# A change to a kernel

A Trainium2 kernel in raw Bass for eight cores. Each change is traced through the code before it is run; then its result is given, and at the end why.

## The inputs

From the reference program:

~~~python
kernel_name = 'mk_recurrent_d1_jaxref_4096_d52e67'
def setup_inputs(seed: int = 0):
    np.random.seed(seed)
    _w = jnp.asarray
    def _L0_attn_setup():
        import jax, jax.numpy as jnp
        import numpy as np
        NUM_HEADS = 32
        NUM_KV_HEADS = 8
        HEAD_DIM = 128
        N_REP = NUM_HEADS // NUM_KV_HEADS
        ROPE_BASE = 10000.0
        NEG_INF = -3.4e+38
        def _rotate_half(x):
            x1, x2 = jnp.split(x, 2, axis=-1)
            return jnp.concatenate((-x2, x1), axis=-1)
        def _rope_cos_sin(B, S, dtype):
            inv_freq = 1.0 / ROPE_BASE ** (jnp.arange(0, HEAD_DIM, 2, dtype=jnp.float32) / HEAD_DIM)
            pos = jnp.arange(S, dtype=jnp.float32)[None, :]
            freqs = pos[..., None] * inv_freq[None, None, :]
            emb = jnp.concatenate((freqs, freqs), axis=-1)
            return (jnp.cos(emb).astype(dtype), jnp.sin(emb).astype(dtype))
        key = jax.random.key(seed)
        ks = jax.random.split(key, 5)
        B, S, D = (1, 2048, 4096)
        KV = NUM_KV_HEADS * HEAD_DIM
        scale = 0.02
        return {'hidden_states': jax.random.normal(ks[0], (B, S, D), dtype=jnp.float32), 'Wq': jax.random.normal(ks[1], (D, D), dtype=jnp.float32) * scale, 'Wk': jax.random.normal(ks[2], (D, KV), dtype=jnp.float32) * scale, 'Wv': jax.random.normal(ks[3], (D, KV), dtype=jnp.float32) * scale, 'Wo': jax.random.normal(ks[4], (D, D), dtype=jnp.float32) * scale}
    _L0_attn_in = _L0_attn_setup()
    def _L0_ffn_setup():
        import jax, jax.numpy as jnp
        import numpy as np
        ALPHA = 32
        R = 16
        SCALING = ALPHA / R
        key = jax.random.key(seed)
        k1, k2, k3, k4 = jax.random.split(key, 4)
        B_, S, D = (4, 2048, 4096)
        H, r, O = (8, R, 4096)
        x = jax.random.normal(k1, (B_, S, D), dtype=jnp.float32)
        A = jax.random.normal(k2, (H, r, D), dtype=jnp.float32) * 0.02
        Bm = jax.random.normal(k3, (H, O, r), dtype=jnp.float32) * 0.02
        Wr = jax.random.normal(k4, (H, D), dtype=jnp.float32) * 0.02
        br = jnp.zeros((H,), dtype=jnp.float32)
        return {'x': x, 'A': A, 'B': Bm, 'Wr': Wr, 'br': br}
    _L0_ffn_in = _L0_ffn_setup()
    _d = {
        "L0_attn_hidden_states": _L0_attn_in["hidden_states"],
        "L0_attn_Wq": _L0_attn_in["Wq"],
        "L0_attn_Wk": _L0_attn_in["Wk"],
        "L0_attn_Wv": _L0_attn_in["Wv"],
        "L0_attn_Wo": _L0_attn_in["Wo"],
        "L0_ffn_A": _L0_ffn_in["A"],
        "L0_ffn_B": _L0_ffn_in["B"],
        "L0_ffn_Wr": _L0_ffn_in["Wr"],
        "L0_ffn_br": _L0_ffn_in["br"],
    }
    _x0 = _d["L0_attn_hidden_states"]
    _d["L0_attn_hidden_states"] = jax.random.normal(jax.random.fold_in(jax.random.key(seed), 1), (4, 4096, 4096), dtype=_x0.dtype)
    del _x0
    return _d
~~~

## The kernel

This version passes the check below. Parts that the changes do not touch are left out, as marked.

~~~python
import math
from contextlib import ExitStack
import numpy as np
import ml_dtypes
import concourse.bass as bass
import concourse.mybir as mybir
from concourse.bass_utils import run_bass_kernel_spmd
F32 = mybir.dt.float32
BF16 = mybir.dt.bfloat16
AF = mybir.ActivationFunctionType
ALU = mybir.AluOpType
AX = mybir.AxisListType
BF = ml_dtypes.bfloat16
S = 4096
D = 4096
HD = 128
NKV = 8
NH = 32
TW = 512
NTB = S // TW
NCD = D // 128
NSLOT = 4
NQ = NSLOT * TW
KVD = NKV * HD
EPS = 1e-5
ISQ = 1.0 / math.sqrt(HD)
CONST_VALS = (EPS, 0.5, -0.5, -1.0, ISQ, 16.0, 1.0)
NPAIR = 2
NSEG = NPAIR * NKV
def job_tiles(s, c):
    tb = s if c < 2 else 7 - s
    rest = list(range(4 * tb))
# ... lines 33 to 48 left out
for _seg in range(NSEG):
    for _sl in range(2):
        _seq = slot_steps(_seg // NKV, _sl)
        _k0 = len(STEP)
        _last = {_c: _k0 + max(i for i, (c, _) in enumerate(_seq) if c == _c) for _c in range(4)}
        _num = {c: len(JOBS) + i for i, c in enumerate(sorted(range(4), key=lambda c: _last[c]))}
        for _c in sorted(range(4), key=lambda c: _last[c]):
            JOBS.append((_seg, _sl, _c, job_tiles(2 * (_seg // NKV) + _sl, _c)))
            STEPS_OF.append([_k0 + i for i, (c, _) in enumerate(_seq) if c == _c])
        STEP += [(_num[c], t) for c, t in _seq]
NSTEP = len(STEP)
# ... lines 60 to 87 left out
FILL = [[] for _ in range(NSTEP)]
CHAIN_END = {}
for _seg in range(NSEG - 1):
    _k = _seg * SEGSTEPS + (28 if _seg % NKV == NKV - 1 else 0)
    for _i in range(8):
# ... lines 93 to 97 left out
        for _n in _counts:
            FILL[_k].append((8 * (_seg + 1) + _i, _c0, _c0 + _n))
# ... lines 100 to 102 left out
NORM = {}
for _k, _q in CHAIN_END.items():
    _at = [k for k in range(_k + 3, _k + (5 if _q % 8 == 7 else 8))
           if not any(d in DENOM for d in (k - 1, k, k + 1))]
    NORM[_at[0] if _at else _k + 3] = _q
OCH = ([(n, s) for n in range(4) for s in range(2)] + [(n, s) for n in range(4) for s in (2, 3)]
       + [(n, s) for n in range(4, NCD) for s in range(4)])
# ... lines 110 to 126 stand in the diff
    cosq = din("cosq", [HD, NQ], BF16)
    sinq = din("sinq", [HD, NQ], BF16)
    Wq = din("Wq", [NH, 128, NCD * 128])
    Wk = din("Wk", [NKV, 128, NCD * 128])
    Wv = din("Wv", [2, 128, NCD * 512])
    Wo = din("Wo", [NCD, 128, NH * 128])
    Wr = din("Wr", [128, NCD * 8])
    br = din("br", [128, NKV])
    Al = din("Al", [128, NCD * 128])
    Bml = din("Bml", [128, D])
    E8 = din("E8", [NKV, 128], BF16)
    masks = din("masks", [2, 128, 1024], BF16)
    ones_sq = din("ones_sq", [128, 128], BF16)
    ident_bf = din("ident_bf", [128, 128], BF16)
    ident_f = din("ident_f", [128, 8], F32)
    constv = din("constv", [128, 12], F32)
    yqT = nc.dram_tensor("yqT", [D, NQ], F32, kind="ExternalOutput").ap()
    kfs = nc.dram_tensor("kfs", [NKV, 128, S], BF16, kind="Internal").ap()
    vts = nc.dram_tensor("vts", [NKV, 128, S], BF16, kind="Internal").ap()
    xnd = nc.dram_tensor("xnd", [NTB, 128, NCD * 256], BF16, kind="Internal").ap()
    aod = nc.dram_tensor("aod", [NSLOT, 128, NH * TW], BF16, kind="Internal").ap()
    with ExitStack() as ctx:
        en = ctx.enter_context
        def sb(name, shape, dt):
            return en(nc.sbuf_tensor(name, shape, dt))
        def sem(name):
            return en(nc.semaphore(name))
        R1 = sb("R1", [128, 65536], BF16)
        XB = [sb(f"XB{i}", [128, NCD * TW], BF16) for i in range(2)]
# ... lines 156 to 164 left out
        ring = [XB[0][:, i * 4096:(i + 1) * 4096] for i in range(4)]
        X1 = XB[1]
        acc = X1[:, 0:2048].bitcast(F32)
        accb = X1[:, 2048:3072]
        aost = [X1[:, 3072 + i * 2048:3072 + (i + 1) * 2048] for i in range(2)]
        qraw = [X1[:, 7168 + i * 1024:7168 + (i + 1) * 1024].bitcast(F32) for i in range(2)]
        low_sb = [X1[:, 9216 + i * 512:9216 + (i + 1) * 512] for i in range(4)]
        a_sb = bm_sb = X1[:, 11264:15360]
        xr = [X1[:, i * 1024:(i + 1) * 1024].bitcast(F32) for i in range(3)]
        xr.append(X1[:, 15360:16384].bitcast(F32))
        gateb = qraw
        sfm_sb = X1[0:8, 7168:8192]
        scb_sb = [X1[:, 8192 + i * 512:8192 + (i + 1) * 512] for i in range(2)]
        t1 = sb("t1", [128, TW], F32)
        t2 = sb("t2", [128, TW], F32)
        lg_sb = [t1[0:8, :], t2[0:8, :]]
        stq = sb("stq", [128, 2 * TW], BF16)
        stsq = [stq[:, 0:TW], stq[:, TW:2 * TW]]
        m_sb, r_sb = stsq
        ko = sb("ko", [128, 2 * TW], BF16)
        kout = [ko[:, 0:TW], ko[:, TW:2 * TW]]
        sqb = kout
        csb = sb("csb", [128, 2 * TW], BF16)
        cosb, sinb = csb[:, 0:TW], csb[:, TW:2 * TW]
        rb = [stq[:].bitcast(F32), csb[:].bitcast(F32)]
        vst = sb("vst", [128, 4 * TW], BF16)
        cosq_sb, sinq_sb = vst[:, 0:1024], vst[:, 1024:2048]
        wrt = sb("wrt", [128, NCD * 8], BF16)
# ... lines 193 to 199 stand in the diff
        kmx = sb("kmx", [128, NKV], F32)
        qn8 = sb("qn8", [128, 8], F32)
        bnd = sb("bnd", [128, 1], F32)
        negB = [sb(f"negB{i}", [128, 1], F32) for i in range(2)]
        lgt = X1[:, 15360:15488].bitcast(F32)
        et = X1[:, 15488:15616].bitcast(F32)
        rmax8 = X1[:, 15616:15632].bitcast(F32)
# ... lines 207 to 212 stand in the diff
              en(nc.psum_tensor("pv1", [128, 512], F32))]
        Qb = en(nc.psum_tensor("qbank", [128, 512], F32))
        Mb = en(nc.psum_tensor("mbank", [128, 512], F32))
        qbf = Qb[:].bitcast(BF16)
        half = (pS[0][:, 0:512], pS[0][:, 512:1024], pS[1][:, 0:512], pS[1][:, 512:1024])
        ld_const = sem("ld_const")
        ld_x = [[sem(f"ld_x{b}{h}") for h in range(4)] for b in range(2)]
        ld_cs = sem("ld_cs")
        ld_wk = [sem(f"ld_wk{g}") for g in range(NKV)]
# ... lines 222 to 227 stand in the diff
        ld_csq = sem("ld_csq")
        ld_mask = sem("ld_mask")
        ld_k = [sem(f"ld_k{i}") for i in range(2)]
        ld_v = [sem(f"ld_v{i}") for i in range(2)]
        ld_ao = [sem(f"ld_ao{i}") for i in range(4)]
        ld_xr = [sem(f"ld_xr{i}") for i in range(4)]
        st_k = [sem(f"st_k{i}") for i in range(2)]
        st_v = sem("st_v")
# ... lines 236 to 240 left out
        pe_kn = sem("pe_kn")
# ... lines 242 to 255 left out
        act_ln = sem("act_ln")
        act_rstd = sem("act_rstd")
        act_ksq = sem("act_ksq")
# ... lines 259 to 274 left out
        dv_sub = sem("dv_sub")
        dv_xn = sem("dv_xn")
        dv_kt = sem("dv_kt")
        dv_k = sem("dv_k")
        dv_kn = sem("dv_kn")
# ... lines 280 to 294 left out
        dv_rcp = sem("dv_rcp")
        dv_sct = sem("dv_sct")
        dv_sfm = sem("dv_sfm")
        dv_low = sem("dv_low")
        dv_sg = sem("dv_sg")
        dv_y = sem("dv_y")
# ... lines 301 to 307 stand in the diff
            return row.rearrange("p (h t) -> p h t", h=2).unsqueeze(2).to_broadcast([128, 2, 8, 256])
        def two(x):
            return x.rearrange("p (h t) -> p h t", h=2)
        def gate_bank(p):
            return Pv[BANK[STEP[p * NKV * SEGSTEPS][0]]]
        def den_bank(j):
            return (Qb, Mb)[j % 2] if on_pe(j) else Mb
        def sync_prog(e):
            e.dma_start(out=cvt[:], in_=constv).then_inc(ld_const, 16)
# ... lines 317 to 323 stand in the diff
                    e.wait_ge(dv_k, tb * NKV)
                e.dma_start(out=cosb, in_=cosk[:, tb * TW:(tb + 1) * TW]).then_inc(ld_cs, 16)
                e.dma_start(out=sinb, in_=sink[:, tb * TW:(tb + 1) * TW]).then_inc(ld_cs, 16)
            def store_k(tb):
                for g in range(NKV):
                    i = tb * NKV + g
                    e.wait_ge(dv_k, i + 1)
                    e.dma_start(out=kfs[g][:, tb * TW:(tb + 1) * TW], in_=kout[i % 2]).then_inc(st_k[i % 2], 16)
            def store_v(tb):
                for hf in range(2):
                    e.wait_ge(act_ve, tb * 8 + 4 * (hf + 1))
                    e.dma_start(out=vts[4 * hf:4 * hf + 4, :, tb * TW:(tb + 1) * TW].rearrange("g p t -> p g t"),
                                in_=vst[:].rearrange("p (g t) -> p g t", g=4)).then_inc(st_v, 16)
# ... lines 337 to 358 left out
            for tb in range(NTB):
                store_k(tb)
                if tb + 1 < NTB:
                    load_cs(tb + 1)
                else:
                    e.wait_ge(pe_k, NTB * NKV)
                    for b in range(2):
                        e.wait_ge(st_xn[b], 16 * 4)
                    load_xn(0)
                store_v(tb)
            e.wait_ge(st_v, 16 * 16)
            for b in range(2):
# ... lines 371 to 376 stand in the diff
            for seg in range(NSEG):
                if seg + 1 < NSEG:
                    load_kv(seg + 1)
                store_ao(seg, 0)
                if seg == NKV - 2:
                    e.wait_ge(pe_q, 8 * NKV)
# ... lines 383 to 392 left out
            def load_xres(i):
# ... lines 394 to 396 left out
                e.dma_start(out=xr[i % 4], in_=xqt[s][:, n * TW:(n + 1) * TW]).then_inc(ld_xr[i % 4], 16)
# ... lines 398 to 414 left out
        def pool_prog(e):
            def load_x(tb):
# ... lines 417 to 420 left out
                dst = XB[b][:].rearrange("p (h c) -> p h c", h=2)
                src = xTt[tb].rearrange("p (h c) -> p h c", h=2)
                for i in range(4):
                    e.dma_start(out=dst[:, :, i * 2048:(i + 1) * 2048],
                                in_=src[:, :, i * 2048:(i + 1) * 2048]).then_inc(ld_x[b][i], 16)
            load_x(0)
            for g in range(NKV):
                e.dma_start(out=wk_sb[g], in_=Wk[g]).then_inc(ld_wk[g], 16)
            for h in range(2):
                if h:
                    load_x(1)
                for i in range(2):
# ... lines 433 to 440 stand in the diff
                e.dma_start(out=ring[i], in_=Wq[i]).then_inc(ld_ring[i], 16)
            e.wait_ge(pe_v, 8 * NTB)
            e.wait_ge(st_xn[1], 16 * 4)
            e.dma_start(out=a_sb, in_=Al).then_inc(ld_a, 16)
            for i in range(4, 2 * NH):
                e.wait_ge(pe_q, 2 * (i - 4) + 2)
# ... lines 447 to 456 left out
        def vector_prog(e):
            e.wait_ge(ld_const, NCONST)
            def stats(n):
                xb = XB[n % 2]
                e.wait_ge(pe_sq, NCD * (n + 1))
                e.tensor_scalar_mul(t2[:], Pv[0][:], 1.0 / D).then_inc(dv_mt, 1)
                e.wait_ge(dv_mt, n + 1)
                e.tensor_mul(t1[:], t2[:], t2[:]).then_inc(dv_msq, 1)
                e.tensor_copy(m_sb, t2[:]).then_inc(dv_m, 1)
                e.wait_ge(dv_msq, n + 1)
                e.scalar_tensor_tensor(t1[:], Pv[1][:], 1.0 / D, t1[:], ALU.mult, ALU.subtract).then_inc(dv_var, 1)
                e.wait_ge(dv_m, n + 1)
                for i in range(4):
                    x4 = xb[:].rearrange("p (h c t) -> p h c t", h=2, c=NCD)[:, :, 8 * i:8 * (i + 1), :]
                    e.tensor_tensor(x4, x4, spread(m_sb), ALU.subtract).then_inc(dv_sub, 1)
                    if i == 0:
# ... lines 473 to 481 stand in the diff
                    K = half[i % 2]
                    e.wait_ge(pe_k, i + 1)
                    if g == 0:
# ... lines 485 to 504 stand in the diff
            def rope_mul(q):
                sl = q % 2
                r = qraw[q % 2]
                cs, sn = cosq_sb[:, sl * TW:(sl + 1) * TW], sinq_sb[:, sl * TW:(sl + 1) * TW]
                e.wait_ge(act_qe, q + 1)
                if q % (8 * NKV) == 0:
# ... lines 511 to 513 left out
                e.tensor_mul(t1[:], r, cs).then_inc(dv_qt, 1)
                e.tensor_mul(t2[0:64, :], r[64:128, :], sn[64:128, :]).then_inc(dv_qt, 1)
                e.tensor_mul(t2[64:128, :], r[0:64, :], sn[0:64, :]).then_inc(dv_qt, 1)
            def rope_add(q):
# ... lines 518 to 522 left out
                e.tensor_add(dst, t1[:].rearrange("p (c t) -> p c t", c=4),
                             t2[:].rearrange("p (c t) -> p c t", c=4)).then_inc(dv_q, 1)
            def qmax(q):
# ... lines 526 to 528 left out
                e.reduce_max(qn8[:, q % 8:q % 8 + 1], Mb[:], axis=AX.X).then_inc(dv_qn, 1)
            def bound(seg):
                e.wait_ge(dv_qn, 8 * (seg + 1))
                if seg == 0:
                    e.wait_ge(dv_kmx, 1)
                if seg:
                    e.wait_ge(dv_nb, seg)
                e.reduce_max(bnd[:], qn8[:], axis=AX.X).then_inc(dv_qm, 1)
                e.wait_ge(dv_qm, seg + 1)
                e.tensor_mul(bnd[:], bnd[:], kmx[:, seg % NKV:seg % NKV + 1]).then_inc(dv_qk, 1)
            def neg_bound(seg):
                e.wait_ge(act_bnd, seg + 1)
                if seg >= 2:
                    e.wait_ge(act_e, (seg - 1) * SEGSTEPS)
                e.tensor_scalar_mul(negB[seg % 2][:], bnd[:], -ISQ).then_inc(dv_nb, 1)
            def gate(p):
                e.wait_ge(pe_lgt, p + 1)
                e.tensor_copy(lgt, Qb[:, 0:64]).then_inc(dv_lgt, 1)
                l3 = lgt.rearrange("p (j h) -> p j h", j=8)
                e.wait_ge(dv_lgt, p + 1)
                e.tensor_tensor(l3, l3, br_b[:].unsqueeze(1).to_broadcast([128, 8, NKV]), ALU.add).then_inc(dv_lgb, 1)
                e.wait_ge(dv_lgb, p + 1)
                e.reduce_max(rmax8, l3, axis=AX.X).then_inc(dv_rmax, 1)
                e.wait_ge(dv_rmax, p + 1)
                e.tensor_tensor(l3, l3, rmax8.unsqueeze(2).to_broadcast([128, 8, NKV]),
                                ALU.subtract).then_inc(dv_lgm, 1)
                e3 = et.rearrange("p (j h) -> p j h", j=8)
                e.wait_ge(act_rexp, p + 1)
                e.reduce_sum(esum8, e3, axis=AX.X).then_inc(dv_esum, 1)
# ... lines 558 to 560 left out
                e.tensor_tensor(sct.rearrange("p (j h) -> p j h", j=8), e3,
                                rcp8.unsqueeze(2).to_broadcast([128, 8, NKV]), ALU.mult).then_inc(dv_sct, 1)
                e.wait_ge(pe_sct, p + 1)
                e.tensor_copy(sfm_sb, qbf[0:8, 0:1024]).then_inc(dv_sfm, 1)
                for sl in range(2):
                    e.wait_ge(pe_low, 2 * p + sl + 1)
                    e.wait_ge(act_scb, 2 * p + sl + 1)
                    e.tensor_tensor(low_sb[2 * p + sl], (gate_bank(p), Mb)[sl][:], scb_sb[sl], ALU.mult).then_inc(dv_low, 1)
            for i in range(2):
                e.wait_ge(st_k[i], 16 * 32)
            e.wait_ge(pe_v, 8 * NTB)
# ... lines 572 to 577 left out
            bound(0)
            neg_bound(0)
            for k in range(NSTEP):
# ... lines 581 to 585 left out
                if t == mask_step(j):
                    if k < 2:
                        e.wait_ge(ld_mask, 32)
                    e.tensor_tensor(P, P, mask_sb[c % 2], ALU.mult).then_inc(dv_mask, 1)
# ... lines 590 to 605 left out
                if k in FINISH:
                    finish_job(e, FINISH[k])
                if k - 3 in CHAIN_END:
                    rope_mul(CHAIN_END[k - 3])
                if k - 1 in NORM:
                    qmax(NORM[k - 1])
                if k - 4 in CHAIN_END:
# ... lines 613 to 620 stand in the diff
            for i in range(NO):
                n, s = OCH[i]
                tt = (t1, t2)[i % 2]
                e.wait_ge(pe_o, i + 1)
                e.wait_ge(act_gate, i + 1)
                if i >= 2:
                    e.wait_ge(dv_y, i - 1)
                e.tensor_tensor(tt[:], half[i % 4], gateb[i % 2], ALU.mult).then_inc(dv_sg, 1)
# ... lines 629 to 631 left out
        def finish_job(e, j):
# ... lines 633 to 638 left out
            e.tensor_tensor(dst, Pv[BANK[j]][:].rearrange("p (h t) -> p h t", h=4),
                            rb[j % 2].rearrange("p (h t) -> p h t", h=4), ALU.mult).then_inc(dv_ao, 1)
        def scalar_prog(e):
            e.wait_ge(ld_const, NCONST)
            def square(n, c):
                b = n % 2
                k = n * NCD + c
                if c % 8 == 0:
                    e.wait_ge(ld_x[b][c // 8], 16 * (n // 2 + 1))
                if n and c == 0:
                    e.wait_ge(dv_xn, 4 * n)
                    e.wait_ge(pe_kn, NKV * n)
                if k >= 2:
                    e.wait_ge(pe_sq, k - 1)
                e.activation(two(stsq[c % 2]), fchunk(XB[b][:], c), AF.Square).then_inc(act_sq, 1)
            def rstd(n):
                e.wait_ge(dv_var, n + 1)
# ... lines 656 to 661 stand in the diff
                for g in range(NKV):
                    i = tb * NKV + g
                    e.wait_ge(dv_k, i + 1)
                    if i >= 2:
                        e.wait_ge(pe_kn, i - 1)
                    e.activation(stsq[i % 2], kout[i % 2], AF.Square).then_inc(act_ksq, 1)
            def value(tb, j):
                v = tb * 8 + j
                e.wait_ge(pe_v, v + 1)
                if j % 4 == 0 and v:
                    e.wait_ge(st_v, 16 * (v // 4))
# ... lines 673 to 689 stand in the diff
            keys(0)
            for j in range(4):
                value(0, j)
            for c in range(NCD):
                square(1, c)
            rstd(1)
            for j in range(4, 8):
                value(0, j)
            for tb in range(1, NTB):
                keys(tb)
                values(tb)
            def evac(q):
                src = half[q % 4] if q < 8 else Qb[:]
# ... lines 703 to 711 left out
            def bound(seg):
                e.wait_ge(dv_qk, seg + 1)
                e.activation(bnd[:], bnd[:], AF.Ln).then_inc(act_bln, 1)
                e.wait_ge(act_bln, seg + 1)
                e.activation(bnd[:], bnd[:], AF.Exp, scale=0.5).then_inc(act_bnd, 1)
            def recip(j):
# ... lines 718 to 720 left out
                e.activation(rb[j % 2], den_bank(j)[:], AF.Ln).then_inc(act_dln, 1)
                e.wait_ge(act_dln, j + 1)
                e.activation(rb[j % 2], rb[j % 2], AF.Exp, scale=-1.0).then_inc(act_drc, 1)
            def gate(p):
                for sl in range(2):
                    e.wait_ge(pe_lg, 2 * p + sl + 1)
                    e.activation(lg_sb[sl], (Qb, Mb)[sl][0:8, :], AF.Copy).then_inc(act_lg, 1)
                e.wait_ge(dv_lgm, p + 1)
                e.activation(et, lgt, AF.Exp).then_inc(act_rexp, 1)
                for sl in range(2):
                    e.wait_ge(pe_scb, 2 * p + sl + 1)
                    e.activation(scb_sb[sl], Qb[:], AF.Copy).then_inc(act_scb, 1)
            e.wait_ge(pe_v, 8 * NTB)
            for b in range(2):
                e.wait_ge(st_k[b], 16 * 32)
            for q in range(8):
                evac(q)
            bound(0)
            for k in range(NSTEP):
# ... lines 740 to 747 left out
                        e.wait_ge(pe_den, STEP[k - NB][0] + 1)
                    elif not on_pe(STEP[k - NB][0]):
                        e.wait_ge(dv_acc, acc_reader(k - NB))
                e.activation(PP[k % NB], pS[k % 2][:], AF.Exp, bias=negB[seg % 2][:, 0:1],
                             scale=ISQ).then_inc(act_e, 1)
                if k - 2 in CHAIN_END:
# ... lines 754 to 761 stand in the diff
            for i in range(NO):
                e.wait_ge(pe_gate, i + 1)
                if i >= 2:
                    e.wait_ge(dv_sg, i - 1)
                e.activation(gateb[i % 2], (Qb, Mb)[i % 2][:], AF.Silu, scale=16.0).then_inc(act_gate, 1)
        def tensor_prog(e):
            e.wait_ge(ld_const, NCONST)
            def stats(n, c):
                b = n % 2
                if c % 8 == 0:
# ... lines 772 to 777 stand in the diff
                e.matmul(Pv[1][:], onec[:], stsq[c % 2], start=(c == 0),
# ... lines 779 to 787 stand in the diff
                    for h in range(4):
                        e.wait_ge(ld_x[tb % 2][h], 16 * (tb // 2 + 1))
                if tb == 0:
                    e.wait_ge(ld_wk[g], 16)
                if i >= 2:
                    e.wait_ge(dv_kt, 3 * (i - 1))
                for c in range(NCD):
                    if g == 0 and c % 8 == 0:
                        e.wait_ge(dv_xn, 4 * tb + c // 8 + 1)
                    m = e.matmul(two(half[i % 2]), wk_sb[g][:, c * 128:(c + 1) * 128],
                                 fchunk(XB[tb % 2][:], c), start=(c == 0), stop=(c == NCD - 1))
                m.then_inc(pe_k, 1)
            def keys(tb):
                for g in range(NKV):
                    i = tb * NKV + g
                    key(i)
                    if g > 1:
# ... lines 805 to 813 stand in the diff
                    if tb == 0 and c % 16 == 0:
                        e.wait_ge(ld_wv[hf][c // 16], 16)
                    m = e.matmul(half[2 + v % 2], XB[tb % 2][:, t0 + c * 256:t0 + c * 256 + 128],
                                 wv_sb[hf][:, c * 512:(c + 1) * 512], start=(c == 0), stop=(c == NCD - 1))
                    if c == NCD - 1:
# ... lines 819 to 826 stand in the diff
            for j in range(4):
                value(0, j)
            for c in range(NCD):
                stats(1, c)
            for j in range(4, 8):
                value(0, j)
            for tb in range(1, NTB):
# ... lines 834 to 836 left out
            def qpiece(q, c0, c1):
                seg, hl, sl = q // 8, (q % 8) // 2, q % 2
                i = seg * 4 + hl
                dst = half[q % 4] if q < 8 else Qb[:]
                if c0 == 0:
                    e.wait_ge(ld_ring[i % 4], 16 * (i // 4 + 1))
                    if q % 8 < 2 and (seg % NKV == 0):
                        e.wait_ge(ld_xn[sl], 32 * (seg // NKV + 1))
                    if q >= 8:
                        e.wait_ge(act_qe, q)
                    elif q >= 4:
                        e.wait_ge(act_qe, q - 3)
                for c in range(c0, c1):
                    m = e.matmul(two(dst), ring[i % 4][:, c * 128:(c + 1) * 128],
                                 fchunk(XN[sl], c), start=(c == 0), stop=(c == NCD - 1))
                if c1 == NCD:
                    m.then_inc(pe_q, 1)
            def qnorm(q, dens):
# ... lines 855 to 859 left out
                e.matmul(Mb[:], onec[:], sqb[q % 2], start=True, stop=True).then_inc(pe_qn, 1)
# ... lines 861 to 876 left out
            def weighted(k):
                j, t = STEP[k]
                seg, sl, c, tiles = JOBS[j]
                n = job_len(j)
                if k % SEGSTEPS == 0:
                    e.wait_ge(ld_v[seg % 2], 16 * (seg // 2 + 1))
                if t == 0:
                    if BANK_BEFORE[j] is not None:
                        e.wait_ge(dv_ao, BANK_BEFORE[j] + 1)
                    if k % (NKV * SEGSTEPS) == 0:
                        e.wait_ge(dv_low, 2 * (seg // NKV) + 1)
                if t == mask_step(j):
                    e.wait_ge(dv_mask, MASKS[k])
                else:
                    e.wait_ge(act_e, k + 1)
                if on_pe(j):
                    sums(k)
                for i in range(2):
                    kt = tiles[2 * t + i]
                    m = e.matmul(Pv[BANK[j]][:], vb[seg % 2][:, kt * 128:(kt + 1) * 128],
                                 PP[k % NB][:, i * 512:(i + 1) * 512],
                                 start=(t == 0 and i == 0), stop=(t == n - 1 and i == 1))
                m.then_inc(pe_pv, 1)
            def sums(k):
# ... lines 901 to 910 left out
                for i in range(2):
                    m = e.matmul(den_bank(j)[:], onec[:], PP[k % NB][:, i * 512:(i + 1) * 512],
# ... lines 913 to 915 left out
            def denom(j, norms):
# ... lines 917 to 928 left out
                for i in range(2):
                    m = e.matmul(Mb[:], onec[:], src[:, i * 512:(i + 1) * 512], start=(i == 0), stop=(i == 1))
                m.then_inc(pe_den, 1)
            def gate(p):
# ... lines 933 to 937 left out
                for sl in range(2):
                    for c in range(NCD):
                        m = e.matmul(two((Qb, Mb)[sl][0:8, :]), wrt[:, c * 8:(c + 1) * 8],
# ... lines 941 to 950 left out
                for i in range(8):
                    m = e.transpose(Qb[:, i * 8:(i + 1) * 8], lg_sb[i // 4][:, (i % 4) * 128:(i % 4 + 1) * 128],
                                    idf[0:8, 0:8])
                m.then_inc(pe_lgt, 1)
                for c in range(NCD):
                    m = e.matmul(two(Mb[:]), a_sb[:, c * 128:(c + 1) * 128], fchunk(XN[1], c),
                                 start=(c == 0), stop=(c == NCD - 1))
                m.then_inc(pe_low, 1)
                e.wait_ge(dv_sct, p + 1)
                for i in range(8):
                    m = e.transpose(qbf[0:8, i * 128:(i + 1) * 128], sct[:, i * 8:(i + 1) * 8], idb[:])
                m.then_inc(pe_sct, 1)
                e.wait_ge(dv_sfm, p + 1)
# ... lines 964 to 974 stand in the diff
                if q:
                    qnorm(q - 1, 0)
            qnorm(7, 0)
            scores(0)
            scores(1)
            norms = 8
            dens = 0
            for k in range(NSTEP):
                j, t = STEP[k]
                if k % (NKV * SEGSTEPS) == 0:
# ... lines 985 to 999 stand in the diff
                    e.wait_ge(ld_bm, 16)
                    e.wait_ge(dv_low, 4)
                    e.wait_ge(act_dln, len(JOBS))
                    e.wait_ge(act_e, NSTEP)
                if i >= 2:
                    e.wait_ge(act_gate, i - 1)
                e.matmul((Qb, Mb)[i % 2][:], bm_sb[:, n * 128:(n + 1) * 128], low_sb[s],
# ... lines 1007 to 1021 left out
def _cos_sin_tables():
# ... lines 1023 to 1025 left out
    emb = np.concatenate([fr, fr], axis=1)
# ... lines 1027 to 1038 left out
def make_in_maps(x, Wq_, Wk_, Wv_, Wo_, A_, B_, Wr_, br_):
# ... lines 1040 to 1045 left out
    def tiled(w):
        w = np.asarray(w, np.float32)
        return np.ascontiguousarray(
            w.reshape(NCD, 128, w.shape[1] // 128, 128).transpose(2, 1, 0, 3)).reshape(-1, 128, NCD * 128)
    def blocked(rows):
        n = rows.shape[0] // TW
        return np.ascontiguousarray(
            rows.reshape(n, TW, NCD, 128).transpose(0, 3, 2, 1)).reshape(n, 128, NCD * TW)
    def halved(rows):
        n = rows.shape[0] // TW
        return np.ascontiguousarray(
            rows.reshape(n, 2, 256, NCD, 128).transpose(0, 4, 1, 3, 2)).reshape(n, 128, NCD * TW)
    Al = tiled(np.asarray(A_, np.float32).reshape(128, D).T)[0]
    Bml = np.ascontiguousarray(
        np.asarray(B_, np.float32).transpose(0, 2, 1).reshape(128, D))
    Wvh = np.ascontiguousarray(
        np.asarray(Wv_, np.float32).reshape(NCD, 128, 2, 512).transpose(2, 1, 0, 3)).reshape(2, 128, NCD * 512)
    Wrt = np.ascontiguousarray(
        np.asarray(Wr_, np.float32).reshape(NKV, NCD, 128).transpose(2, 1, 0)).reshape(128, NCD * 8)
    shared = {
# ... lines 1066 to 1070 left out
        "br": np.tile(np.asarray(br_, np.float32).reshape(1, NKV), (128, 1)),
        "Al": Al, "Bml": Bml,
        "E8": E8m.astype(BF),
        "ones_sq": np.ones((128, 128), np.float32).astype(BF),
        "ident_bf": np.eye(128, dtype=np.float32).astype(BF),
        "ident_f": np.eye(128, dtype=np.float32)[:, 0:8].copy(),
# ... lines 1077 to 1080 left out
    for c in range(8):
        b, sub = c // 2, c % 2
        xb = x[b]
        ktok = np.concatenate([block_tokens(sub, tb) for tb in range(NTB)])
        qtok = np.concatenate([slot_tokens(sub, s) for s in range(NSLOT)])
        mk = np.zeros((2, 128, 2, 4, 128), np.float32)
        for ab in range(2):
# ... lines 1088 to 1094 stand in the diff
                  "sinq": np.ascontiguousarray(sinS[:, qtok]).astype(BF),
                  "masks": mk.reshape(2, 128, 1024).astype(BF)})
        in_maps.append(m)
    return in_maps
def kernel(L0_attn_hidden_states, L0_attn_Wq, L0_attn_Wk, L0_attn_Wv, L0_attn_Wo,
           L0_ffn_A, L0_ffn_B, L0_ffn_Wr, L0_ffn_br):
    x = np.asarray(L0_attn_hidden_states, dtype=np.float32)
# ... lines 1102 to 1105 left out
    res = run_bass_kernel_spmd(nc, in_maps, core_ids=list(range(8)))
    out = np.empty((B, S, D), dtype=np.float32)
# ... lines 1108 to 1113 left out
~~~

## The check

Each version is built for the chip and then run in the instruction-level simulator with its race detector on. The run must end, and the outputs must be finite and agree with the reference within bounds. A version can fail by a data race, a semaphore race, a deadlock, NaN or inf, wrong values, a read of memory that it has not written, or a refusal by the build. The simulator fills memory that was never written with NaN and refuses most reads of bytes that still belong to an earlier tile. The race detector takes semaphore waits and drains, with what follows from them, as order. Queue order serves between TensorE's matmuls and transposes, except in the row-tile case below; on another engine it does not order a compute instruction's write after an earlier compute instruction's read, whatever the distance. It also counts as data races, when nothing orders them, two engines on one PSUM bank and 32-partition quadrant, reads included; two matmuls from different row tiles of one tiling mode into one bank and quadrant; and two Pool instructions in which different Q7 cores both read or both write the same 16 partitions, the cores being counted from each operand's start partition. A wait on an engine's compute instruction covers its earlier compute instructions. Most reads of SBUF or PSUM bytes last written under another tensor's name are refused, padding included.

## Change 1, to the kernel above

~~~diff
--- before.py
+++ after.py
@@ -110,17 +110,13 @@
 NO = len(OCH)
 def wo_done(n):
     return max(i for i, (m, _) in enumerate(OCH) if m == n) + 1
-def v_stats(j):
-    first = (0, 3, 10, 17, 24, 32, 32, 32, 32)
-    return list(range(first[j], first[j + 1]))
-V_AT = {0: (22, 25, 28)}
-def v_at(j):
-    return V_AT.get(j, (3, 7, 11, 15, 18, 21, 24, 27))
+K_MOMENTS = ((), (), (0,), (1,), (2,), (3,), (4, 5), (6, 7))
 def build_program():
     nc = bass.Bass("TRN2", target_bir_lowering=False)
     def din(name, shape, dt=F32):
         return nc.dram_tensor(name, shape, dt, kind="ExternalInput").ap()
     xTt = din("xTt", [NTB, 128, NCD * TW])
+    xNt = din("xNt", [NTB, 4, 128, D])
     xqt = din("xqt", [NSLOT, 128, NCD * TW])
     cosk = din("cosk", [HD, S], BF16)
     sink = din("sink", [HD, S], BF16)
@@ -193,7 +189,9 @@
         onec = sb("onec", [128, 128], BF16)
         idb = sb("idb", [128, 128], BF16)
         idf = sb("idf", [128, 8], F32)
-        e8b = sb("e8b", [8, 128], BF16)
+        bnst = sb("bnst", [128, 48], F32)
+        mv = sb("mv", [128, 8], F32)
+        rs = sb("rs", [128, 4], F32)
         br_b = sb("br_b", [128, NKV], F32)
         cvt = sb("cvt", [128, 12], F32)
         kn = sb("kn", [128, NTB * NKV], F32)
@@ -207,6 +205,8 @@
         esum8 = X1[:, 15632:15648].bitcast(F32)
         rcp8 = X1[:, 15648:15664].bitcast(F32)
         sct = X1[:, 15664:15728]
+        e8b = X1[0:8, 15744:15872]
+        nat = [t1[:].bitcast(BF16), t2[:].bitcast(BF16)]
         pS = [en(nc.psum_tensor("pSA", [128, 1024], F32)),
               en(nc.psum_tensor("pSB", [128, 1024], F32))]
         Pv = [en(nc.psum_tensor("pv0", [128, 512], F32)),
@@ -222,6 +222,13 @@
         ld_wv = [[sem(f"ld_wv{h}{i}") for i in range(2)] for h in range(2)]
         ld_a = sem("ld_a")
         ld_wr = sem("ld_wr")
+        ld_e8 = sem("ld_e8")
+        ld_nat = [sem(f"ld_nat{i}") for i in range(2)]
+        pe_mr = sem("pe_mr")
+        dv_bn = sem("dv_bn")
+        dv_mv = sem("dv_mv")
+        dv_dg = sem("dv_dg")
+        dv_mr = sem("dv_mr")
         ld_bm = sem("ld_bm")
         ld_ring = [sem(f"ld_ring{i}") for i in range(4)]
         ld_xn = [sem(f"ld_xn{i}") for i in range(2)]
@@ -301,7 +308,7 @@
         blk = en(nc.Block())
         for i, val in enumerate(CONST_VALS):
             nc.const_aps.register(F32, val, cvt[:, i:i + 1])
-        NCONST = 16 * 6
+        NCONST = 16 * 5
         def fchunk(x, c):
             return x.rearrange("p (h c t) -> p c h t", h=2, c=NCD)[:, c]
         def spread(row):
@@ -317,7 +324,6 @@
             e.dma_start(out=onec[:], in_=ones_sq).then_inc(ld_const, 16)
             e.dma_start(out=idb[:], in_=ident_bf).then_inc(ld_const, 16)
             e.dma_start(out=idf[:], in_=ident_f).then_inc(ld_const, 16)
-            e.dma_start(out=e8b[:], in_=E8).then_inc(ld_const, 16)
             e.dma_start(out=br_b[:], in_=br).then_inc(ld_const, 16)
             def load_cs(tb):
                 if tb:
@@ -371,6 +377,7 @@
                 e.wait_ge(st_k[b], 16 * 32)
             load_csq(0)
             e.wait_ge(pe_v, 8 * NTB)
+            e.dma_start(out=e8b, in_=E8).then_inc(ld_e8, 16)
             load_kv(0)
             for i in range(2):
                 e.dma_start(out=mask_sb[i], in_=masks[i]).then_inc(ld_mask, 16)
@@ -433,8 +440,19 @@
                     e.dma_start(out=wv_sb[h][:, i * 8192:(i + 1) * 8192],
                                 in_=Wv[h][:, i * 8192:(i + 1) * 8192]).then_inc(ld_wv[h][i], 16)
             e.dma_start(out=wrt[:], in_=Wr).then_inc(ld_wr, 16)
+            def load_nat(u):
+                n, j, i = 2 + u // 16, (u % 16) // 4, u % 4
+                if u < 2:
+                    e.wait_ge(dv_xn, 8)
+                else:
+                    e.wait_ge(dv_bn, 2 * (u - 1))
+                e.dma_start(out=nat[u % 2], in_=xNt[n, j][:, i * 1024:(i + 1) * 1024]).then_inc(ld_nat[u % 2], 16)
             for tb in range(2, NTB):
+                for u in range(16 * (tb - 2), 16 * (tb - 2) + 2):
+                    load_nat(u)
                 load_x(tb)
+                for u in range(16 * (tb - 2) + 2, 16 * (tb - 1)):
+                    load_nat(u)
             e.wait_ge(pe_v, 8 * (NTB - 1))
             e.wait_ge(st_xn[0], 16 * 4)
             for i in range(4):
@@ -473,9 +491,46 @@
                         e.wait_ge(act_rstd, n + 1)
                     e.wait_ge(dv_sub, 4 * n + i + 1)
                     e.tensor_tensor(x4, x4, spread(r_sb), ALU.mult).then_inc(dv_xn, 1)
+            def moments(u):
+                j, i = u // 4, u % 4
+                e.wait_ge(ld_nat[u % 2], 16 * (u // 2 + 1))
+                if i == 0 and j:
+                    e.wait_ge(dv_mv, j)
+                for h in range(2):
+                    a = 6 * (2 * i + h)
+                    e.bn_stats(bnst[:, a:a + 6], nat[u % 2][:, h * 512:(h + 1) * 512]).then_inc(dv_bn, 1)
+                if i == 3:
+                    e.wait_ge(dv_bn, 2 * (u + 1))
+                    e.bn_aggr(mv[:, 2 * (j % 4):2 * (j % 4) + 2],
+                              bnst[:].rearrange("p (n s) -> p n s", s=6)).then_inc(dv_mv, 1)
+            def normalise(n):
+                xb = XB[n % 2]
+                m2 = mv[:].rearrange("p (j s) -> p j s", s=2)
+                eye = idb[:].unsqueeze(1).to_broadcast([128, 4, 128])
+                e.wait_ge(dv_mv, 4 * (n - 1))
+                e.wait_ge(act_ksq, NKV * n)
+                for b in range(2):
+                    e.wait_ge(st_k[b], 16 * 4 * n)
+                e.tensor_tensor(kout[0].rearrange("p (j t) -> p j t", j=4), eye,
+                                m2[:, :, 0:1].to_broadcast([128, 4, 128]), ALU.mult).then_inc(dv_dg, 1)
+                e.wait_ge(act_rstd, n + 1)
+                e.tensor_tensor(kout[1].rearrange("p (j t) -> p j t", j=4), eye,
+                                rs[:].unsqueeze(2).to_broadcast([128, 4, 128]), ALU.mult).then_inc(dv_dg, 1)
+                e.wait_ge(pe_kn, NKV * n)
+                for i, row in enumerate((m_sb, r_sb)):
+                    e.wait_ge(pe_mr, 2 * (n - 2) + i + 1)
+                    e.tensor_copy(row, Pv[i][:]).then_inc(dv_mr, 1)
+                for i in range(4):
+                    x4 = xb[:].rearrange("p (h c t) -> p h c t", h=2, c=NCD)[:, :, 8 * i:8 * (i + 1), :]
+                    e.wait_ge(ld_x[n % 2][i], 16 * (n // 2 + 1))
+                    if i == 0:
+                        e.wait_ge(dv_mr, 2 * (n - 1))
+                    e.tensor_tensor(x4, x4, spread(m_sb), ALU.subtract).then_inc(dv_sub, 1)
+                    e.wait_ge(dv_sub, 4 * n + i + 1)
+                    e.tensor_tensor(x4, x4, spread(r_sb), ALU.mult).then_inc(dv_xn, 1)
             def kmax(i):
                 e.wait_ge(pe_kn, i + 1)
-                e.reduce_max(kn[:, i:i + 1], Mb[:], axis=AX.X).then_inc(dv_kn, 1)
+                e.reduce_max(kn[:, i:i + 1], (Mb, Qb)[i % 2][:], axis=AX.X).then_inc(dv_kn, 1)
             def keys(tb):
                 for g in range(NKV):
                     i = tb * NKV + g
@@ -485,20 +540,28 @@
                         e.wait_ge(ld_cs, 32 * (tb + 1))
                     if i:
                         e.wait_ge(dv_k, i)
-                    e.tensor_mul(t1[:], K, cosb).then_inc(dv_kt, 1)
-                    e.tensor_mul(t2[0:64, :], K[64:128, :], sinb[64:128, :]).then_inc(dv_kt, 1)
-                    e.tensor_mul(t2[64:128, :], K[0:64, :], sinb[0:64, :]).then_inc(dv_kt, 1)
+                    e.tensor_mul(Pv[0][:], K, cosb).then_inc(dv_kt, 1)
+                    e.tensor_mul(Pv[1][0:64, :], K[64:128, :], sinb[64:128, :]).then_inc(dv_kt, 1)
+                    e.tensor_mul(Pv[1][64:128, :], K[0:64, :], sinb[0:64, :]).then_inc(dv_kt, 1)
                     e.wait_ge(dv_kt, 3 * (i + 1))
                     if i >= 2:
                         e.wait_ge(st_k[i % 2], 16 * (i // 2))
                         e.wait_ge(act_ksq, i - 1)
-                    e.tensor_add(kout[i % 2], t1[:], t2[:]).then_inc(dv_k, 1)
+                    e.tensor_add(kout[i % 2], Pv[0][:], Pv[1][:]).then_inc(dv_k, 1)
                     if g > 1:
                         kmax(i - 2)
+                    if 1 <= tb and tb + 1 < NTB:
+                        for u in K_MOMENTS[g]:
+                            moments(16 * (tb - 1) + u)
                 kmax(tb * NKV + NKV - 2)
                 kmax(tb * NKV + NKV - 1)
             for tb in range(NTB):
-                stats(tb)
+                if tb < 2:
+                    stats(tb)
+                else:
+                    for u in range(8, 16):
+                        moments(16 * (tb - 2) + u)
+                    normalise(tb)
                 keys(tb)
             e.wait_ge(dv_kn, NTB * NKV)
             e.reduce_max(kmx[:], kn[:].rearrange("p (t g) -> p g t", g=NKV), axis=AX.X).then_inc(dv_kmx, 1)
@@ -613,8 +676,8 @@
                     rope_add(CHAIN_END[k - 4])
                 if k - 1 in NORM and NORM[k - 1] % 8 == 7:
                     bound(NORM[k - 1] // 8)
-                if k - 4 in NORM and NORM[k - 4] % 8 == 7:
-                    neg_bound(NORM[k - 4] // 8)
+                if k - 3 in NORM and NORM[k - 3] % 8 == 7:
+                    neg_bound(NORM[k - 3] // 8)
                 if k % (NKV * SEGSTEPS) == 1:
                     gate(k // (NKV * SEGSTEPS))
             finish_job(e, len(JOBS) - 1)
@@ -656,6 +719,12 @@
                 e.activation(t1[:], t1[:], AF.Ln, bias=EPS).then_inc(act_ln, 1)
                 e.wait_ge(act_ln, n + 1)
                 e.activation(r_sb, t1[:], AF.Exp, scale=-0.5).then_inc(act_rstd, 1)
+            def rstd_nat(n):
+                e.wait_ge(dv_mv, 4 * (n - 1))
+                e.activation(rs[:].unsqueeze(2), mv[:].rearrange("p (j s) -> p j s", s=2)[:, :, 1:2],
+                             AF.Ln, bias=EPS).then_inc(act_ln, 1)
+                e.wait_ge(act_ln, n + 1)
+                e.activation(rs[:], rs[:], AF.Exp, scale=-0.5).then_inc(act_rstd, 1)
             def keys(tb):
                 e.wait_ge(dv_xn, 4 * (tb + 1))
                 e.dma_start(out=xnd[tb], in_=XB[tb % 2][:, 0:8192]).then_inc(st_xn[tb % 2], 16)
@@ -673,17 +742,10 @@
                 e.activation(vst[:].rearrange("p (g t) -> p g t", g=4)[:, :, (j % 4) * 128:(j % 4 + 1) * 128],
                              half[2 + v % 2].rearrange("p (g t) -> p g t", g=4), AF.Copy).then_inc(act_ve, 1)
             def values(tb):
-                with_stats = tb + 1 < NTB
                 for j in range(8):
-                    if with_stats:
-                        for c in v_stats(j)[0 if j == 0 else 2:]:
-                            square(tb + 1, c)
-                        if j < 7:
-                            for c in v_stats(j + 1)[:2]:
-                                square(tb + 1, c)
                     value(tb, j)
-                    if with_stats and j == 4:
-                        rstd(tb + 1)
+                    if tb + 1 < NTB and j == 2:
+                        rstd_nat(tb + 1)
             for c in range(NCD):
                 square(0, c)
             rstd(0)
@@ -754,8 +816,8 @@
                     evac(CHAIN_END[k - 2])
                 if k in FINISH:
                     recip(FINISH[k])
-                if k - 4 in NORM and NORM[k - 4] % 8 == 7:
-                    bound(NORM[k - 4] // 8)
+                if k - 3 in NORM and NORM[k - 3] % 8 == 7:
+                    bound(NORM[k - 3] // 8)
                 if k % (NKV * SEGSTEPS) == 1:
                     gate(k // (NKV * SEGSTEPS))
             recip(len(JOBS) - 1)
@@ -772,6 +834,7 @@
                     e.wait_ge(ld_x[b][c // 8], 16 * (n // 2 + 1))
                 if c == 0 and n:
                     e.wait_ge(dv_var, n)
+                    e.wait_ge(dv_k, NKV * n)
                 e.matmul(two(Pv[0][:]), onec[:], fchunk(XB[b][:], c),
                          start=(c == 0), stop=(c == NCD - 1))
                 e.wait_ge(act_sq, n * NCD + c + 1)
@@ -779,9 +842,14 @@
                          stop=(c == NCD - 1)).then_inc(pe_sq, 1)
             def knorm(i):
                 e.wait_ge(act_ksq, i + 1)
-                if i:
-                    e.wait_ge(dv_kn, i)
-                e.matmul(Mb[:], onec[:], stsq[i % 2], start=True, stop=True).then_inc(pe_kn, 1)
+                if i >= 2:
+                    e.wait_ge(dv_kn, i - 1)
+                e.matmul((Mb, Qb)[i % 2][:], onec[:], stsq[i % 2], start=True, stop=True).then_inc(pe_kn, 1)
+            def spread_stats(n):
+                e.wait_ge(dv_k, NKV * n)
+                for i in range(2):
+                    e.wait_ge(dv_dg, 2 * (n - 2) + i + 1)
+                    e.matmul(Pv[i][:], onec[:], kout[i], start=True, stop=True).then_inc(pe_mr, 1)
             def key(i):
                 tb, g = i // NKV, i % NKV
                 if g == 0:
@@ -805,9 +873,7 @@
                         knorm(i - 2)
             def value(tb, j):
                 v, hf, jt = tb * 8 + j, j // 4, j % 4
-                with_stats = tb >= 1 and tb + 1 < NTB
                 t0 = (jt // 2) * 8192 + (jt % 2) * 128
-                todo = v_stats(j) if with_stats else []
                 if v >= 2:
                     e.wait_ge(act_ve, v - 1)
                 for c in range(NCD):
@@ -819,8 +885,8 @@
                         m.then_inc(pe_v, 1)
                     if j == 0 and c in (4, 20):
                         knorm(tb * NKV + (NKV - 2 if c == 4 else NKV - 1))
-                    if c in v_at(j) and v_at(j).index(c) < len(todo):
-                        stats(tb + 1, todo[v_at(j).index(c)])
+                    if j == 4 and c == 28 and 1 <= tb and tb + 1 < NTB:
+                        spread_stats(tb + 1)
             for c in range(NCD):
                 stats(0, c)
             keys(0)
@@ -964,11 +1030,13 @@
                 for sl in range(2):
                     if sl:
                         e.wait_ge(act_scb, 2 * p + 1)
-                    e.matmul(Qb[:], e8b[:], sfm_sb[:, sl * 512:(sl + 1) * 512],
+                    e.wait_ge(ld_e8, 16)
+                    e.matmul(Qb[:], e8b, sfm_sb[:, sl * 512:(sl + 1) * 512],
                              start=True, stop=True).then_inc(pe_scb, 1)
                 e.wait_ge(act_scb, 2 * p + 2)
             e.wait_ge(act_ve, 8 * NTB)
             e.wait_ge(dv_kt, 3 * NTB * NKV)
+            e.wait_ge(dv_k, NTB * NKV)
             e.wait_ge(dv_kn, NTB * NKV)
             for q in range(8):
                 qpiece(q, 0, NCD)
@@ -985,15 +1053,15 @@
                     gate(k // (NKV * SEGSTEPS))
                 if k + 2 < NSTEP:
                     scores(k + 2)
-                weighted(k)
-                for q, c0, c1 in FILL[k]:
-                    qpiece(q, c0, c1)
                 if k in DENOM:
                     denom(DENOM[k], norms)
                     dens += 1
                 if k in NORM:
                     qnorm(NORM[k], dens)
                     norms += 1
+                weighted(k)
+                for q, c0, c1 in FILL[k]:
+                    qpiece(q, c0, c1)
             for i in range(NO):
                 n, s = OCH[i]
                 if i == 0:
@@ -1088,7 +1156,7 @@
             mk[ab, :, 0] = tri[:, None, :]
             mk[ab, :, 1] = 1.0 if own_chunk(sub, ab) > own_chunk(1 - sub, ab) else 0.0
         m = dict(shared)
-        m.update({"xTt": halved(xb[ktok]), "xqt": blocked(xb[qtok]),
+        m.update({"xTt": halved(xb[ktok]), "xNt": xb[ktok].reshape(NTB, 4, 128, D), "xqt": blocked(xb[qtok]),
                   "cosk": np.ascontiguousarray(cosT[:, ktok]).astype(BF),
                   "sink": np.ascontiguousarray(sinS[:, ktok]).astype(BF),
                   "cosq": np.ascontiguousarray(cosT[:, qtok]).astype(BF),
~~~

### Trace

1. The diff, hunk by hunk.
 - `v_stats`, `V_AT` and `v_at` go; `K_MOMENTS` and the DRAM input `xNt` [8,4,128,4096] arrive.
 - SBUF: `e8b` (256 B) goes; `bnst` (192 B), `mv` (32 B) and `rs` (16 B) arrive. `e8b` becomes a view of X1 at 15744:15872; `nat` views t1 and t2 as bf16.
 - Semaphores: eight new ones. `NCONST` goes from 96 to 80, with the E8 load moved after `pe_v`.
 - Pool: `load_nat` around `load_x`.
 - Vector: `moments`, `normalise`, `kmax` alternating Mb/Qb, and RoPE products in Pv[0] and Pv[1].
 - Attention loop: `bound`/`neg_bound` one step earlier, `denom`/`qnorm` ahead of `weighted`.
 - Scalar: `rstd_nat`. Tensor: extra `dv_k` waits, `knorm` on two banks, `spread_stats`.
 - Host: `xNt` is filled.

2. Constants and space. Six counted loads become five with E8 removed, matching `NCONST = 16 * 5`. The new tensors total 240 B against 256 B freed. Eight semaphores are added; the earlier total is partly left out.

3. `e8b` in X1. It sits after `sct` (15664:15728) and `a_sb` (ends 15360), inside xr[3] (15360:16384). The load follows `e.wait_ge(pe_v, 8 * NTB)`, so every PE read of XB1 is over; the xnd store reads only columns 0:8192. The PE reads it after `e.wait_ge(ld_e8, 16)`. xr[3] already shared bytes with `sct`, and its load wait is left out.

4. `nat` in t1/t2: does the first load race with stats(1)? Units 0 and 1 wait `dv_xn` 8, the last instruction of stats(1), which follows ACT's `act_rstd` 2, so the t1 and t2 uses are done. The RoPE products in `keys` no longer touch either. Unit u waits `dv_bn` 2(u-1), that is, units 0 to u-2 finished: u=2 waits 2, u=50 waits 98, u=95 waits 188. `ld_nat[u%2]` is awaited at 16(u//2+1), with one load in flight per semaphore. The f32 to bf16 cast is issued from Pool, where casting is allowed.

5. Moments count. Block 2 uses units 0-7 in keys(1) at g=2..7 (1,1,1,1,2,2) and 8-15 before normalise(2). Block 7 ends at unit 95. `bnst` reuse waits `dv_mv` j; the aggregate waits `dv_bn` 2(u+1). `normalise(2)` waits `dv_mv` 4, and n=7 waits 24 = 96/4.

6. Could Pool and DVE block each other? Units 0,1 precede load_x(2), the rest follow. load_x(3) follows units 16,17, which need `dv_bn` 30 and 32, reached before normalise(2). Units 18-31 are needed in keys(2) and after it; load_x(3)'s own wait is left out, but the XB1 reader is block 1, whose PE work precedes key(16). No cycle appears in printed lines.

7. The spread cycle for n=2. ACT evacuates values 0 to 2 of block 1, then `rstd_nat` waits `dv_mv` 4. PE value j=4 needs `act_ve` v-1, which is value 2 evacuated, so it reaches c=28. `spread_stats` waits `dv_k` 16 and `dv_dg` 1, then 2. DVE gives the first after `act_ksq` 16 and both `st_k` at 128, the second after `act_rstd` 3. ACT needs only DVE's aggregates. This ends.

8. Reuse around it. DVE rewrites kout only after `pe_mr` is met for both rows, so PE has read both diagonals. `m_sb`/`r_sb` are overwritten after `pe_kn` 16. Next block's ACT squares follow `dv_xn`. mv is overwritten by block n+1 after DVE waited `act_rstd` n+1 and `pe_mr`. rs follows through `dv_mv`. The token order matches too: column j*128+p of Pv is row p of `xNt[n, j]`, and ones times a diagonal spreads it.

9. Pv bank order. stats(1) on PE now waits `dv_k` 8 before writing; the attention phase adds `e.wait_ge(dv_k, NTB * NKV)`. Between keys, DVE waits `dv_k` i. knorm(i) waits `dv_kn` i-1, covering the earlier use of the same one of Mb/Qb. No collision shows.

10. Operand legality of the RoPE lines. `e.tensor_mul(Pv[0][:], K, cosb)` has one PSUM input and one SBUF input with an fp32 PSUM output: legal. The two half products likewise. Then:
 `e.tensor_add(kout[i % 2], Pv[0][:], Pv[1][:])`
 Previously its inputs were t1 and t2 in SBUF. Now both are tensor inputs in PSUM. The Trainium skill's PSUM page states that a VectorE instruction may take at most one tensor input from PSUM, and that given two the second reads as zeros with no error reported. Neither operand is a pointer scalar, and the instruction is not one of the excepted pairs. Is there another copy of either product? None is written.

11. Follow it. For i=0, kout[0] would become K·cos + 0, losing the rotate-half term for every key; the same holds at i=30 and i=63. The result goes to kfs through `store_k` and to knorm. Queries get their full rotation from t1 and t2 in `rope_add`, so scores no longer depend on relative position correctly. Values stay finite: |K·cos| is bounded, and `negB` is computed from these same keys. The attention output, and hence yqT, would differ broadly. Whether the builder refuses the pair before a run is not stated; the skill's "no error" points to a silent result.

12. Remaining places. `bound` and `neg_bound` at NORM+3: DVE's `bound` runs at NORM+1, ACT's at NORM+3 and `neg_bound` at NORM+3, so producers come first; negB reuse keeps its `act_e` wait. `denom` and `qnorm` ahead of `weighted`: their waits are partly left out. `sums` shares Mb with them, and that ordering cannot be closed from the printed lines.

13. Weighing. Ordering and counts close wherever printed. The two-PSUM-input add runs 64 times on every schedule and changes every key, so it ranks first. The forecast is finite wrong values; a refusal by the build is the next possibility, and a pass follows only if the simulator reads both PSUM inputs.

Verdict before the run: it gives wrong values (chance of passing: 32 in 100).

### Result

The version was refused by the build.

~~~text
AssertionError: tensor_tensor: in0 and in1 cannot both be in PSUM; an instruction reads at most one non-scalar input from PSUM (copy one to SBUF first)
  line 1173, in kernel: nc = build_program()
  line 1086, in build_program: blk.vector(vector_prog)
  line 565, in vector_prog: keys(tb)
  line 550, in keys: e.tensor_add(kout[i % 2], Pv[0][:], Pv[1][:]).then_inc(dv_k, 1)
~~~

## Trying a fix

Step 10 found this fault: the refused `tensor_tensor` is `e.tensor_add(kout[i % 2], Pv[0][:], Pv[1][:])`, whose in0 and in1 are both PSUM tensors. One product needs SBUF outside t1 and t2, which now hold `nat`; `kout[i % 2]` is the add's own destination.

~~~diff
--- before.py
+++ after.py
@@ -541,12 +541,12 @@
                     if i:
                         e.wait_ge(dv_k, i)
-                    e.tensor_mul(Pv[0][:], K, cosb).then_inc(dv_kt, 1)
-                    e.tensor_mul(Pv[1][0:64, :], K[64:128, :], sinb[64:128, :]).then_inc(dv_kt, 1)
-                    e.tensor_mul(Pv[1][64:128, :], K[0:64, :], sinb[0:64, :]).then_inc(dv_kt, 1)
-                    e.wait_ge(dv_kt, 3 * (i + 1))
                     if i >= 2:
                         e.wait_ge(st_k[i % 2], 16 * (i // 2))
                         e.wait_ge(act_ksq, i - 1)
-                    e.tensor_add(kout[i % 2], Pv[0][:], Pv[1][:]).then_inc(dv_k, 1)
+                    e.tensor_mul(Pv[0][:], K, cosb).then_inc(dv_kt, 1)
+                    e.tensor_mul(kout[i % 2][0:64, :], K[64:128, :], sinb[64:128, :]).then_inc(dv_kt, 1)
+                    e.tensor_mul(kout[i % 2][64:128, :], K[0:64, :], sinb[0:64, :]).then_inc(dv_kt, 1)
+                    e.wait_ge(dv_kt, 3 * (i + 1))
+                    e.tensor_add(kout[i % 2], Pv[0][:], kout[i % 2]).then_inc(dv_k, 1)
                     if g > 1:
                         kmax(i - 2)
~~~

The add now has one PSUM input. The store and square waits precede the first write of `kout`, and after `normalise` the `pe_mr` waits cover the diagonals. Counts and space are unchanged. The earlier waits close no cycle, since knorm(i-4) precedes key(i). New risks: the sine product is rounded to bf16, and the hidden faults may lie in `denom` and `qnorm` ahead of `weighted`, whose waits are partly left out. A pass is somewhat likelier than not. Chance of passing: 66 in 100.

The patched version passed the check.

The run confirms that the patched version builds and passes; it was not run on a chip. The patch cures the fault. It gives up the fp32 sine product, now rounded to bf16 in `kout`, and part of an overlap: the products of key i now wait for the store and square of key i-2. The move of `denom` and `qnorm` ahead of `weighted` passed only with the rest, so it is not proven alone.

## Why change 1 failed

The deciding rule is at most one non-scalar PSUM input per instruction, the excepted pairs aside. The message states it, and the Trainium skill's PSUM page gives the same limit for VectorE tensor inputs.

The kernel before the change was protected by operand placement: `e.tensor_add(kout[i % 2], t1[:], t2[:])` read two SBUF tensors.

The build refuses the failing version, so no program exists and nothing reaches a chip.

The trace in hindsight. Step 10 found the deciding line and rule. Steps 11 and 13 drew the wrong outcome from them. Step 11 says "the skill's "no error" points to a silent result", and step 13 ranks finite wrong values first. That assumed that the builder would emit the instruction. The page's sentence about reading zeros describes an instruction that executes, and one that the builder refuses never does.

The check comes in order: each version is built, then simulated, and a refusal by the build is a listed failure. Both operands are declared with `nc.psum_tensor`, so their memory is known when `tensor_add` is called. Those two facts make refusal at least as likely as wrong values, though the assertion's existence is printed nowhere before the message.

The 32 per cent chance of passing also sat poorly beside step 13's own finding of a fault on every schedule. The counts in steps 2, 4, 5 and 7 recount correctly. The orderings argued in steps 3 to 9 were first run in the patched version, which passed with its store and square waits moved ahead of the products.

To carry over. When a change moves VectorE operands into PSUM, count the PSUM tensor inputs, pointer scalars left out, of every instruction that reads them. If there are two, and the instruction is not one of the excepted pairs, forecast a build refusal before reasoning about the values that they would give.
